# A change to a kernel

A Trainium2 kernel in raw Bass. Each change is traced through the code before it is run; then its result is given, and at the end why.

## The inputs

From the reference program:

~~~python
kernel_name = 'mk_xattn_ffn_d1_seqx_r4_b34ea5'
~~~

The reference program's inputs, by name, type and shape:

~~~text
x: float32 [8, 256, 256]
ctx_1024: float32 [8, 77, 256]
L0_xattn_ln_gamma: float32 [256]
L0_xattn_ln_beta: float32 [256]
L0_xattn_w_q: float32 [256, 1024]
L0_xattn_w_kv: float32 [256, 2048]
L0_xattn_w_out: float32 [1024, 256]
L0_xattn_b_out: float32 [256]
L0_xattn_gate: float32 [1]
L0_ffn_w_gate: int32 [768, 256]
L0_ffn_w_up: int32 [768, 256]
L0_ffn_w_down: int32 [256, 768]
~~~

## The kernel

This version passes the check below. Parts that the changes do not touch are left out, as marked.

~~~python
from contextlib import ExitStack
import concourse.bass as bass
from concourse import mybir
F32 = mybir.dt.float32
F32R = mybir.dt.float32r
I32 = mybir.dt.int32
ACT = mybir.ActivationFunctionType
ALU = mybir.AluOpType
AXIS_X = mybir.AxisListType.X
P = 128
BANK = 512
HEADS = 16
# ... lines 13 to 26 stand in the diff
ACT_FIRST = "Ta C0 C1 E2 O0 X E3 C2 WO C3 Tb E0 O1 E1 Y0 Y1".split()
POOL_FIRST = "P2 Ta X P3 WO B Tb P0 P1 XS2".split()
ACT_FILLS = "Y0 Y1".split()
PE_END = "O0.7 O1.7 G5.7 p0 p1 xa xb g0 q0 q1 g1 g2 g3 g4 g5 d0 d1 e0 e1".split()
PE_IN_PIECES = "D0.7 D1.7".split()
ACT_END = ("E3.7 t0.7 t1.7 t2.7 h0.7 C2.7 t3.7 h1.7 C3.7 h2.7 t4.7 h3.7 O1.7 h4.7 xa t5.7 xb h5.7 "
           "t0.8 t1.8 h0.8 t2.8 h1.8 t3.8 h2.8 t4.8 h3.8 t5.8 h4.8 h5.8").split()
DVE_END = ("Z3.7 H0.7 H1.7 H2.7 H3.7 H4.7 O1.7 R0.7 na0 na1 na2 na3 na4 na5 na6 na7 na8 na9 na10 na11 R1.7 nb0 nb1 la nb2 nb3 "
           "nb4 nb5 nb6 nb7 nb8 nb9 nb10 nb11 lb xa H5.7 xb H0.8 Y0.7 H1.8 Y1.7 H2.8 H3.8 H4.8 H5.8 Y0.8 Y1.8").split()
POOL_END = "P3.7 h0.7 h1.7 B.7 h2.7 h3.7 h4.7 h5.7 h0.8 h1.8 h2.8 h3.8 h4.8 h5.8".split()
PE_START = "v0 XT v1 v2 v3 S0 v4 FL S1 v5 v6 v7 v8 v9".split()
ACT_START = "Ta X v0 v1 v2 v3 Tb v4 E0 v5 TG E1 v6 v7 v8 v9".split()
DVE_START = "LN B0 B1 B2 BC M0 BR s4 M1 Z0 Z1 s5 s6 s7 BI".split()
# ... lines 40 to 46 stand in the diff
EXACT = 4096.0
KEYS_WHOLE = 64
QUANT = 1.0 / 127.0
def xattn_ffn_kernel(nc, x, ctx_in, ln_gamma, ln_beta, w_q, w_kv, w_out, b_out, gate,
                     w_gate, w_up, w_down, out):
    B, S, D = x.shape
    K = ctx_in.shape[1]
    INNER = w_q.shape[1]
    DH = INNER // HEADS
    HID = w_gate.shape[0]
    DC = D // P
    NT = S // P
    IC = INNER // P
    FC = HID // P
    HK = HEADS * K
    HG = HEADS // 2
# ... lines 63 to 67 left out
    SCALE = DH ** -0.5
    NU = 2 * NT
    GK = HG * K
    BK = HB * K
    Q = NT * P
    WP = 4
    WK_AT = (0, 1, 2, 4, 6, IC)
    VS = 4
    LN_STEPS = 2 + 9
    X_STEPS = 4 + 12
    HALVES = 2
    HR = HG // HALVES
    NEW = K - KEYS_WHOLE
    ROOMS = 2
# ... lines 82 to 88 stand in the diff
    ctx_rows = ctx_in.rearrange("b k d -> (b k) d")
    v_scratch = nc.dram_tensor("v_scratch", (CR, INNER), F32, kind="Internal").ap()
    whole, weights_in, parts_in, before_loop = ExitStack(), ExitStack(), ExitStack(), ExitStack()
    with whole:
        def sem(name):
            return whole.enter_context(nc.semaphore(name))
        def sb(name, shape, dt=F32, where=whole):
            return where.enter_context(nc.sbuf_tensor(name, shape, dt))
# ... lines 97 to 114 left out
        with weights_in:
# ... lines 116 to 118 left out
            wo_raw = sb("wo_raw", [P, IC, D], where=weights_in)
# ... lines 120 to 152 left out
        v_whole = sb("v_whole", [P, 2, HR * DH])
        v_rest = sb("v_rest", [P, 2, HR * DH])
# ... lines 155 to 157 left out
        pt = sb("pt", [P, HR + 1, Q])
        rest = sb("rest", [P, ROOMS, P])
        sb("pt_gap", [P, (HG - HR - 1) * Q - ROOMS * P])
        o_hi = sb("o_hi", [P, IC, Q], F32R)
        o_lo = sb("o_lo", [P, IC, Q], F32R)
# ... lines 163 to 182 left out
        ps = whole.enter_context(nc.psum_tensor("ps", [P, 8, BANK], F32))
        ps_p = ps[:, 4:6, :]
        s_in = {n: sem(f"in_{n}") for n in "wq wv wo wg wu wd small".split()}
# ... lines 186 to 203 left out
        xln_in, xres_in, v_in, y_out = sem("xln_in"), sem("xres_in"), sem("v_in"), sem("y_out")
# ... lines 205 to 210 left out
        olo_done, x2lo_done, gated, hid_done = sem("olo_done"), sem("x2lo_done"), sem("gated"), sem("hid_done")
        x1_done, stat_done, ln_step, x1hat_done = sem("x1_done"), sem("stat_done"), sem("ln_step"), sem("x1hat_done")
        aggr_done, spare_cleared = sem("aggr_done"), sem("spare_cleared")
        consts_set = sem("consts_set")
        xhat_done, y_done = sem("xhat_done"), sem("y_done")
        exp_done, ohi_done = sem("exp_done"), sem("ohi_done")
        pt_copied, pt_rest_copied = sem("pt_copied"), sem("pt_rest_copied")
        thi_done, tanh_done, hhi_done = sem("thi_done"), sem("tanh_done"), sem("hhi_done")
        x2hi_done, xn_done, xnhi_done = sem("x2hi_done"), sem("xn_done"), sem("xnhi_done")
# ... lines 220 to 233 stand in the diff
                    m = stand_in[n]
                    return (s_act, by_act[m]) if m in by_act else (s_dve, by_dve[m])
                if not (isinstance(b, int) and b == 0):
                    if n == "X1T":
                        return x2lo_done, b
                    if n[0] == "G":
                        return hid_done, FC * (b - 1) + k + 1
                    if n[0] == "D":
                        return y_done, NT * (b - 1) + k + 1
                at -= len(MISC_BANKS)
            return None
        def wait(eng, s, value):
            if isinstance(value, int) and value <= 0:
# ... lines 247 to 249 left out
        for step in "k0 k1 k2 w0 w1 k3 k4 w2 w3 k5 k6 k7".split():
            jobs += [("k" if step[0] == "k" else "wq", int(step[1:]))]
        jobs += [("t", i, n, c) for i in range(IC) for n in range(2) for c in range(DC)]
        first_t, last_t = jobs.index(("t", 0, 0, 0)), len(jobs) - 1
        first_v = len(jobs)
        jobs += [("v", r, n) for r in range(RC) for n in range(2)]
        last_v = len(jobs) - 1
        first_f = len(jobs)
        stand_in = {n: first_f + i for i, n in enumerate(m for m in PE_ORDER if m == "X1T" or m[0] in "GD")}
        copied_at = {"X1" if n == "X1T" else ("H" if n[0] == "G" else "Y") + n[1]: m for n, m in stand_in.items()}
        jobs += [(w, f) for w in ("wg", "wu", "wd") for f in range(FC // 2)]
        other = MISC_BANKS[0]
        def banks_of(n):
# ... lines 263 to 265 left out
            if j[0] == "k":
                at = 2 * ((j[1] + 1) % 3) if j[1] > 0 else 6
# ... lines 268 to 270 left out
            if j[0] == "t":
                at = 2 * ((n - first_t) % 4)
                return [at, at + 1]
            if j[0] == "v":
                at = V_BANKS[n - first_v]
                return [other if at is None else at]
            return [bank[{m: n for n, m in stand_in.items()}[n]]]
        def job_of(token):
            if token[0] == "v":
                return first_v + int(token[1:])
        act_t = {first_t + i for i in range(4 * IC) if str(i % 16) in ACT_TS}
        both = [n for n in range(first_t)]
        act_jobs = both + sorted(act_t) + [job_of(s) for s in ACT_START if job_of(s) is not None]
        dve_jobs = both + [n for n in range(first_t, first_v) if n not in act_t]
        dve_jobs += [job_of(s) for s in DVE_START if job_of(s) is not None]
        act_jobs += [copied_at[s] for s in ACT_FILLS]
        dve_jobs += [copied_at[s] for s in DVE_ORDER if s in copied_at and s not in ACT_FILLS]
        by_act = {n: i + 1 for i, n in enumerate(act_jobs)}
        by_dve = {n: i + 1 for i, n in enumerate(dve_jobs)}
        holder, before = {}, []
# ... lines 291 to 293 left out
        def evacuated(eng, n):
            if n in by_act:
                eng.wait_ge(s_act, by_act[n])
            if n in by_dve:
                eng.wait_ge(s_dve, by_dve[n])
# ... lines 299 to 302 left out
        def score_bank(b, u, r):
            return SCORE_BANKS[(2 * NU * b + 2 * u + r) % len(SCORE_BANKS)]
        def last(b):
            return isinstance(b, int) and b == B
        def hid_of(b, f):
            return t_all[:, 0, f, 0:Q] if last(b) else hid[:, f % 2, :]
# ... lines 309 to 315 stand in the diff
            if last(b):
                return ps[:, LAST_DOWN_BANKS[t], 0:D]
            return ps[:, FORMER_DOWN_BANK if b == B - 1 and t == 0 else bank[f"D{t}"], 0:D]
        def x1t_psum(t):
            return ps[:, LAST_X1T_BANKS[t], 0:DC * P].rearrange("p (c q) -> p c q", c=DC)
        def rows(r):
            return min(P, CR - r * P)
        def psum_of(n):
            j, b = jobs[n], banks_of(n)[0]
            if j[0] == "ctx":
                return ps[:, b, 0:DC * P].rearrange("p (c r) -> p c r", c=DC)[:, :, 0:rows(j[1])]
            if j[0] == "v":
                return ps[0:rows(j[1]), b, :]
            if j[0] == "k":
                return ps[:, b:b + 2, 0:HC]
            if j[0] == "t":
                return ps[:, b:b + 2, 0:HC].rearrange("p e (b k) -> p e b k", k=K)
            return ps[:, b, :].rearrange("p (c r) -> p c r", c=2)
# ... lines 334 to 407 left out
        def _(sp):
            def weights_in_place(i):
                if i == 1:
                    sp.wait_ge(s_wol, 1)
                if i == 2:
                    sp.wait_ge(s_ln, 2 * X_STEPS)
                for f in range(FC // 2):
                    evacuated(sp, first_f + i * FC // 2 + f)
                sp.dma_start((wg, wu, wd)[i][:].bitcast(F32), (wg_t, wu_t, wd_t)[i][:]).then_inc(s_wf[i], 16)
            def load_res(b):
                if isinstance(b, int) and b == 0:
                    sp.wait_ge(s_job, last_v + 1)
                if isinstance(b, int) and b == 1:
                    sp.wait_ge(s_wf[0], 16)
                if not (isinstance(b, int) and b < 2):
                    sp.wait_ge(y_out, 16 * (b - 1))
                sp.dma_start(residual_of(b), x_dram[:, b]).then_inc(xres_in, 16)
            def load_ln(n):
                if n < B:
                    sp.wait_ge(xhat_done, NT * n)
                    sp.dma_start(x_ln[:], x_dram[:, n]).then_inc(xln_in, 16)
            def store(b):
                if last(b):
                    for t in range(NT):
                        sp.wait_ge(y_done, NT * (b - 1) + t + 1)
                        sp.dma_start(out_dram[:, b - 1, t], residual_of(b, 1)[:, t]).then_inc(y_out, 16)
                    return
                sp.wait_ge(y_done, NT * b)
                sp.dma_start(out_dram[:, b - 1], residual_of(b, 1)).then_inc(y_out, 16)
            def load_v_whole(n):
                if isinstance(n, int) and n == 1:
                    weights_in_place(0)
                    weights_in_place(1)
                    for s in s_vrow:
                        sp.wait_ge(s, 16)
                if isinstance(n, int) and n == 0:
                    sp.wait_ge(v_zeroed, 1)
                wait(sp, pv_done, 2 * n)
                v_rows = v_scratch.rearrange("(b k) n -> b k n", k=K)[n]
                whole_keys = (slice(NEW, K), slice(0, KEYS_WHOLE))
                for r in range(HALVES):
                    half = slice(r * KEYS_WHOLE, (r + 1) * KEYS_WHOLE)
                    sp.dma_start(v_whole[half].rearrange("k g (j d) -> k (g j) d", d=DH),
                                 v_rows[whole_keys[r]].rearrange("k (h r d) -> k r h d", r=HALVES, d=DH)[:, r]).then_inc(v_in, 16)
            def load_v_rest(n, r, heads=range(HR)):
                v_rows = v_scratch.rearrange("(b k) n -> b k n", k=K)[n]
# ... lines 454 to 461 stand in the diff
                    load_v_rest(n, r)
            w_kv_rows = w_kv.rearrange("(c p) n -> p c n", p=P)
            whole_rows = ctx_rows[0:(RC - 1) * P, :].rearrange("(r p) d -> p r d", p=P)
            sp.dma_start(ctx_raw[:, 0:CTX_FIRST, :], whole_rows[:, 0:CTX_FIRST, :]).then_inc(s_ctx[0], 16)
            for i in range(WP):
                cols = slice(i * INNER // WP, (i + 1) * INNER // WP)
                sp.dma_start(wk_raw[:, :, cols], w_kv_rows[:, :, cols]).then_inc(s_wk[i], 16)
                if i == 0:
                    sp.dma_start(ctx_raw[:, CTX_FIRST:RC - 1, :], whole_rows[:, CTX_FIRST:RC - 1, :]).then_inc(s_ctx[1], 16)
                    sp.dma_start(ctx_raw[0:rows(RC - 1), RC - 1, :], ctx_rows[(RC - 1) * P:CR, :]).then_inc(s_ctx[1], 16)
            sp.dma_start(wq_raw[:], w_q.rearrange("(c p) n -> p c n", p=P)).then_inc(s_in["wq"], 16)
            def load_room(b):
                sp.dma_start(x_room(b), x_dram[:, b]).then_inc(s_xs[(b - 1) % 4], 16)
            sp.dma_start(x_ln[:], x_dram[:, 0]).then_inc(xln_in, 16)
            for b in range(1, FIRST_X):
                load_room(b)
            sp.dma_start(wv_raw[:], w_kv_rows[:, :, INNER:2 * INNER]).then_inc(s_in["wv"], 16)
            for name, raw, w in (("wg", wg_raw, w_gate), ("wu", wu_raw, w_up), ("wd", wd_raw, w_down)):
                sp.dma_start(raw[:].bitcast(I32), w.rearrange("(r p) n -> p r n", p=P)).then_inc(s_in[name], 16)
            load_room(4)
            sp.dma_start(gamma[:], ln_gamma.rearrange("(c p) -> p c", p=P),
                          allow_slow_non_contiguous=True).then_inc(s_in["small"], 16)
            sp.dma_start(beta[:], ln_beta.rearrange("(c p) -> p c", p=P),
                          allow_slow_non_contiguous=True).then_inc(s_in["small"], 16)
            sp.dma_start(tgate[:], gate.rearrange("(a n) -> a n", a=1).to_broadcast([P, 1])).then_inc(s_in["small"], 16)
            sp.dma_start(bias[:], b_out.rearrange("(a n) -> a n", a=1).to_broadcast([P, D])).then_inc(s_in["small"], 16)
            for b in range(5, B):
# ... lines 489 to 509 stand in the diff
                    load_v_rest(0, 0, range(HR - 2))
                if r == 3:
                    load_v_rest(0, 0, range(HR - 2, HR))
                    load_v_rest(0, 1)
            stages = {"RES": ("now", load_res), "LN": ("next", lambda n: load_ln(n + 1)), "WD": ("first", weights_in_place, 2),
                      "OUT": ("ffn", store), "V": ("next", load_v)}
# ... lines 516 to 518 left out
            sp.wait_ge(y_out, 16 * (B - 1 + NT))
        @block.tensor
        def _(pe):
            mm = nc.tensor.matmul
            def first_keys(o, ws):
                pe.wait_ge(s_wkh, 1)
                for n2 in range(2):
                    cols = slice(n2 * HC, (n2 + 1) * HC)
                    rows_read = (HC - 1) // P if n2 == 0 else RC - 1
                    pe.wait_ge(s_act, by_act[rows_read])
                    for c in range(DC):
                        mm(o[:, n2, :], wk_hi[:, c, ws], ct_hi[:, c, cols], start=c == 0, stop=False)
                    if n2 == 0:
                        pe.wait_ge(s_wkl, 1)
                    for c in range(DC):
                        mm(o[:, n2, :], wk_lo[:, c, ws], ct_hi[:, c, cols], start=False, stop=False)
            def last_of_first_keys(o, ws):
                for n2 in range(2):
                    cols = slice(n2 * HC, (n2 + 1) * HC)
# ... lines 538 to 541 left out
            def job(n):
# ... lines 543 to 556 left out
                if kind == "k":
# ... lines 558 to 561 left out
                    elif i in WK_AT:
                        pe.wait_ge(s_wkl, WK_AT.index(i) + 1)
# ... lines 564 to 571 left out
                if kind == "wq":
                    if j[1] == 0:
                        pe.wait_ge(s_in["wq"], 16)
# ... lines 575 to 579 left out
                if kind == "t":
                    i, half, c = j[1:]
# ... lines 582 to 601 left out
                if kind in ("wg", "wu", "wd"):
                    if j[1] == 0:
                        which = ("wg", "wu", "wd").index(kind)
                        pe.wait_ge(s_float[which], 1)
                        if which > 0:
                            pe.wait_ge(s_large[which - 1], 1)
# ... lines 608 to 618 left out
            def warm_up(at, times):
                for _ in range(times):
                    mm(ps[:, at, 0:P], tanh_g[:, 0, 0:P], tanh_g[:, 0, 0:P], start=True, stop=True)
            def transpose_largest():
                pe.wait_ge(s_row, 1)
                pe.wait_ge(xn_done, DC)
                nc.tensor.transpose(ps[0:1, bank["XT"], 0:P], largest_row[:], ident[:]).then_inc(s_rows, 1)
# ... lines 626 to 628 left out
            for n in range(first_v):
                job(n)
            def claim(b, name):
                if isinstance(b, int) and b < 0:
                    return
                user = last_user(b, name)
                if user:
                    pe.wait_ge(*user)
            def scores(b, u):
                g, t = divmod(u, NT)
                if u == 0:
# ... lines 640 to 647 stand in the diff
                    wait(pe, sub_done, 2 * NU * b + 2 * u + r + 1 - len(SCORE_BANKS))
                    cols = slice((g * HG + r * HB) * K, (g * HG + (r + 1) * HB) * K)
                    for c in range(DC):
                        mm(o, xn_hi[:, c, qs], t_hi[:, c, cols], start=c == 0, stop=False)
                    if t == 0 and r == 0:
                        pe.wait_ge(tlo_done, 2 * b + g + 1)
                    for c in range(DC):
                        mm(o, xn_hi[:, c, qs], t_lo[:, c, cols], start=False, stop=False)
                    if u == 0 and r == 0:
                        pe.wait_ge(xnlo_done, b + 1)
                    for c in range(DC):
                        ins = mm(o, xn_lo[:, c, qs], t_hi[:, c, cols], start=False, stop=c == DC - 1)
                    ins.then_inc(scores_done, 1)
            def transpose_probs(b, g, t):
                u = NT * g + t
                pe.wait_ge(probs_done, NU * b + u + 1)
                if isinstance(b, int) and b == 0 and u == 0:
                    for at in (4, 5):
                        evacuated(pe, last_v - V_BANKS[::-1].index(at))
                if t == 0:
                    wait(pe, olo_done, NU * b + 2 * g)
                else:
                    pe.wait_ge(pt_copied, NU * b + u)
                for j in range(HR):
                    ins = nc.tensor.transpose(ps_p[:, 0, j * P:(j + 1) * P], probs[:, u, j * NEXT + NEW:j * NEXT + NEW + P], ident[:])
                ins.then_inc(pt_done, 1)
                pe.wait_ge(rest_done, NU * b + u + 1)
                nc.tensor.transpose(ps_p[:, 1, t * P:(t + 1) * P], rest[:, (NU * b + u) % ROOMS, :], ident[:]).then_inc(pt_rest_done, 1)
            def values(b, g):
                pe.wait_ge(pt_copied, NU * b + NT * (g + 1))
# ... lines 678 to 693 stand in the diff
                if isinstance(n, int) and n == 0:
                    evacuated(pe, last_t)
                if isinstance(n, int) and n == 1:
                    pe.wait_ge(s_flag, 1)
                claim(n - 1, "XT")
                for c in range(DC):
                    for t in range(NT):
                        ins = nc.tensor.transpose(ps[:, bank["XT"], c * Q + t * P:c * Q + (t + 1) * P],
                                                  x_hat[:, t, c * P:(c + 1) * P], ident[:])
                ins.then_inc(xt_done, 1)
            def transpose_x1(b):
                pe.wait_ge(x1hat_done, NT * b)
                for c in range(DC):
                    for t in range(NT):
                        ins = nc.tensor.transpose(ps[:, bank["X1T"], c * Q + t * P:c * Q + (t + 1) * P],
# ... lines 709 to 719 left out
            def gate_up(b, f, general):
# ... lines 721 to 724 left out
                claim(b, f"G{f}")
                fs = slice(f * P, (f + 1) * P)
                o = gate_up_psum(b, f)
                for w, at in ((wg, 0), (wu, Q)):
                    for x2 in (x2_hi, x2_lo):
                        if f == 0 and at == 0 and x2 is x2_lo:
                            pe.wait_ge(x2lo_done, b)
                        for c in range(DC):
                            ins = mm(o[:, at:at + Q], whole(w[:, c, fs], general), whole(x2[:, c, :], general),
                                     start=x2 is x2_hi and c == 0, stop=x2 is x2_lo and c == DC - 1)
                ins.then_inc(gu_done, 1)
# ... lines 736 to 742 stand in the diff
                if LAST_BANKS[f] == FORMER_DOWN_BANK:
                    pe.wait_ge(y_done, NT * (B - 2) + 1)
                fs = slice(f * P, (f + 1) * P)
                o = gate_up_psum(B, f)
                for w, at in ((wg, 0), (wu, Q)):
                    for x2 in (x2_hi, x2_lo):
                        if f == 0 and w is wg and x2 is x2_lo:
                            pe.wait_ge(x2lo_done, B + 1)
                        for c in range(DC):
                            ins = mm(o[:, at:at + Q], whole(w[:, c, fs], general), whole(x2[:, c, :], general),
                                     start=x2 is x2_hi and c == 0, stop=x2 is x2_lo and c == DC - 1)
                ins.then_inc(gu_done, 1)
            def down_piece(b, t, first, end, general):
                if b == B and t == 1 and first == 0:
                    pe.wait_ge(y_done, NT * (B - 1))
                if b == B - 1 and t == 1 and first == 0:
                    pe.wait_ge(x1_done, NT * (B - 1) + 1)
                o = down_psum(b, t)
                ts = slice(t * P, (t + 1) * P)
                for f in range(first, end):
                    if t == 0:
                        pe.wait_ge(hhi_done, FC * (b - 1) + f + 1)
                    mm(o, whole(h_hi[:, f, ts], general), whole(wd[:, f, :], general), start=f == 0, stop=False)
                    if t == 0:
                        pe.wait_ge(hlo_done, FC * (b - 1) + f + 1)
                    ins = mm(o, whole(h_lo[:, f, ts], general), whole(wd[:, f, :], general), start=False, stop=f == FC - 1)
                if end == FC:
                    ins.then_inc(down_done, 1)
            def down(b, t, general):
                if t == 0:
                    pe.wait_ge(s_wf[2], 16)
                claim(b, f"D{t}")
                o = ps[:, bank[f"D{t}"], 0:D]
                ts = slice(t * P, (t + 1) * P)
                for f in range(FC):
                    if t == 0:
                        pe.wait_ge(hhi_done, FC * (b - 1) + f + 1)
                    mm(o, whole(h_hi[:, f, ts], general), whole(wd[:, f, :], general), start=f == 0, stop=False)
                    if t == 0:
                        pe.wait_ge(hlo_done, FC * (b - 1) + f + 1)
                    ins = mm(o, whole(h_lo[:, f, ts], general), whole(wd[:, f, :], general), start=False, stop=f == FC - 1)
                ins.then_inc(down_done, 1)
            def project(b, t):
                if isinstance(b, int) and b == 0 and t == 0:
                    pe.wait_ge(s_wol, 1)
                claim(b, f"O{t}")
# ... lines 789 to 800 stand in the diff
                stages = {"X1T": ("ffn", transpose_x1), "XT": ("next", transpose_x)}
                for u in range(NU):
                    stages[f"S{u}"] = ("next" if u < HOISTED else "now", scores, u)
                    stages[f"T{u}"] = ("now", transpose_probs, u // NT, u % NT)
                for t in range(NT):
                    stages[f"V{t}"] = ("now", values, t)
                    stages[f"D{t}"] = ("ffn", down, t, general)
                    stages[f"O{t}"] = ("now", project, t)
                for f in range(FC):
                    stages[f"G{f}"] = ("ffn", gate_up, f, general)
                stages["job"], stages["fill"] = job, lambda name: job(stand_in[name])
                for t in range(NT):
                    stages["x" + "ab"[t]] = ("start", transpose_x1_tile, t)
                    stages[f"p{t}"] = ("start", down_piece, B - 1, t, 0, FC - 1, general)
                    stages[f"q{t}"] = ("start", down_piece, B - 1, t, FC - 1, FC, general)
                    stages[f"d{t}"] = ("start", down_piece, B, t, 0, FC - 1, general)
                    stages[f"e{t}"] = ("start", down_piece, B, t, FC - 1, FC, general)
                for f in range(FC):
# ... lines 819 to 824 left out
            with pe.If(inexact_here < 1):
                first_round(PE_ORDER, stages_of(False))
                other_rounds(PE_ORDER, stages_of(False), PE_END + PE_IN_PIECES)
                finish(PE_END, stages_of(False))
            with pe.Else():
                first_round(PE_ORDER, stages_of(True))
                other_rounds(PE_ORDER, stages_of(True), PE_END + PE_IN_PIECES)
                finish(PE_END, stages_of(True))
        @block.scalar
        def _(act):
            def copy(n):
                act.wait_ge(s_job, n + 1)
                if n < first_t:
                    for part in parts(n):
                        ins = nc.scalar.copy(part[1], part[0])
                    ins.then_inc(s_act, 1)
                else:
                    if jobs[n][0] == "v" and jobs[n][1] == VS:
                        act.wait_ge(s_vrow[v_slot(VS)], 16)
                    nc.scalar.copy(target(n), psum_of(n)).then_inc(s_act, 1)
            def wk_part(i):
                cols = slice(WK_AT[i] * P, WK_AT[i + 1] * P)
# ... lines 847 to 853 stand in the diff
                if jobs[n][0] == "k" and jobs[n][1] < 3:
                    wk_part(jobs[n][1] + 2)
                if n < first_v:
                    copy(n)
                if jobs[n] == ("ctx", 0):
                    wk_part(0)
                if jobs[n] == ("ctx", RC - 1):
                    wk_part(1)
            def tanh_of_gate():
                act.wait_ge(s_in["small"], 64)
                nc.scalar.activation(tgate[:], tgate[:], ACT.Tanh).then_inc(s_tgate, 1)
            def exponentials(b, u):
                act.wait_ge(sub_done, 2 * (NU * b + u + 1))
                nc.scalar.activation(probs[:, u, :], probs[:, u, :], ACT.Exp, scale=SCALE).then_inc(exp_done, 1)
            def copy_pt(b, g, t):
                u = NT * g + t
                act.wait_ge(pt_done, NU * b + u + 1)
                if t == 0:
                    wait(act, pv_done, 2 * b + g)
                    if isinstance(b, int) and b == 0 and g == 0:
# ... lines 874 to 876 left out
                nc.scalar.copy(pt[:, 0:HR, t * P:(t + 1) * P],
                               ps_p[:, 0, :].rearrange("k (j q) -> k j q", j=HR)).then_inc(pt_copied, 1)
                if t == NT - 1:
                    act.wait_ge(pt_rest_done, NU * b + u + 1)
                    nc.scalar.copy(pt[:, HR, :], ps_p[:, 1, 0:Q]).then_inc(pt_rest_copied, 1)
            def copy_o(b, g):
                act.wait_ge(pv_done, 2 * b + g + 1)
                for i in range(2):
                    n = 2 * g + i
                    if n == 0:
                        wait(act, proj_done, NT * b)
                        if isinstance(b, int) and b == 0:
# ... lines 889 to 896 stand in the diff
                    act.wait_ge(s_dve, max(by_dve[m] for m in by_dve if m <= last_t))
                    act.wait_ge(s_act, max(by_act[m] for m in by_act if m <= last_t))
                if not (isinstance(n, int) and n == 0):
                    act.wait_ge(scores_done, 2 * (NU * (n - 1) + NT * (g + 1)))
                    act.wait_ge(tlo_done, 2 * (n - 1) + g + 1)
                nc.scalar.copy(t_hi[:, :, g * GK:(g + 1) * GK],
                               t_all[:, :, n, g * GK:(g + 1) * GK]).then_inc(thi_done, 1)
            def affine_x(n):
                act.wait_ge(xt_done, n + 1)
                if isinstance(n, int) and n == 0:
                    act.wait_ge(s_in["small"], 64)
                if not (isinstance(n, int) and n == 0):
                    act.wait_ge(xnhi_done, n)
                    act.wait_ge(xnlo_done, n)
                for c in range(DC):
                    nc.scalar.activation(xn[:, c, :], ps[:, bank["XT"], c * Q:(c + 1) * Q], ACT.Identity,
                                         scale=gamma[:, c:c + 1], bias=beta[:, c:c + 1]).then_inc(xn_done, 1)
                act.wait_ge(xn_done, DC * (n + 1))
                if not (isinstance(n, int) and n == 0):
                    act.wait_ge(scores_done, 2 * NU * n)
                nc.scalar.copy(xn_hi[:], xn[:]).then_inc(xnhi_done, 1)
            def split_x2(b):
                act.wait_ge(x2t_done, b)
                nc.scalar.copy(x2_hi[:], ps[:, bank["X1T"], :].rearrange("p (c q) -> p c q", c=DC)).then_inc(x2hi_done, 1)
            def split_x2_tile(t):
                act.wait_ge(x2t_done, B + t)
                nc.scalar.copy(x2_hi[:, :, tile(t)], x1t_psum(t)).then_inc(x2hi_done, 1)
            def tanh(b, f):
                act.wait_ge(gu_done, FC * (b - 1) + f + 1)
                if f >= 2 and not last(b):
                    act.wait_ge(gated, FC * (b - 1) + f - 1)
                nc.scalar.activation(tanh_of(b, f), gate_up_psum(b, f)[:, 0:Q], ACT.Tanh,
                                     scale=QUANT / 2).then_inc(tanh_done, 1)
            def split_h(b, f):
                if b == 1 and f == 0:
                    act.wait_ge(s_wf[2], 16)
                act.wait_ge(hid_done, FC * (b - 1) + f + 1)
                nc.scalar.copy(h_hi[:, f, :], hid_of(b, f)).then_inc(hhi_done, 1)
# ... lines 935 to 955 left out
        def _(pool):
# ... lines 957 to 962 left out
            for i in range(len(WK_AT) - 1):
                cols = slice(WK_AT[i] * P, WK_AT[i + 1] * P)
                pool.wait_ge(s_wkh, i + 1)
                nc.gpsimd.tensor_tensor(wk_lo[:, :, cols], wk_raw[:, :, cols], wk_hi[:, :, cols].bitcast(F32),
                                        ALU.subtract).then_inc(s_wkl, 1)
            pool.wait_ge(s_in["wv"], 16)
            nc.gpsimd.tensor_copy(wv_hi, wv_raw[:]).then_inc(s_wvh, 1)
            pool.wait_ge(s_wvh, 1)
            nc.gpsimd.tensor_tensor(wv_lo, wv_raw[:], wv_hi.bitcast(F32), ALU.subtract).then_inc(s_wvl, 1)
# ... lines 972 to 977 left out
            def x_scales(first, end):
                pool.wait_ge(consts_set, 3)
                pool.wait_ge(s_aggr, NT * end)
                at = slice(NT * first, NT * end)
                step(nc.gpsimd.tensor_copy(mean1[:, at], mv1[:, at, 0]))
                step(nc.gpsimd.tensor_scalar(var1[:, at], mv1[:, at, 1], 1.0 + EPS, EPS * EPS, ALU.mult, ALU.add))
                rsqrt(step, rstd1[:, at], var1[:, at], half1[:, at], tmp1[:, at])
                assert steps[0] % X_STEPS == 0
            def to_float(i):
                name, raw = (("wg", wg_raw), ("wu", wu_raw), ("wd", wd_raw))[i]
                pool.wait_ge(s_in[name], 16)
                nc.gpsimd.tensor_copy(raw[:], raw[:].bitcast(I32)).then_inc(s_float[i], 1)
            def wout_lo():
                pool.wait_ge(s_woh, 1)
                nc.gpsimd.tensor_tensor(wo_lo[:], wo_raw[:], wo_hi[:].bitcast(F32), ALU.subtract).then_inc(s_wol, 1)
            def zero_rest():
                pool.wait_ge(s_job, last_t + 1)
                nc.gpsimd.memset(v_rest[:], 0.0).then_inc(v_zeroed, 1)
            def zero_ends():
# ... lines 997 to 999 left out
                nc.gpsimd.memset(rest[:], 0.0).then_inc(rest_zeroed, 1)
            def normalise(b, u):
                pool.wait_ge(rec_done, NU * b + u + 1)
                n = NU * b + u
                pairs = probs[:, u, :].rearrange("p (j c) -> p j c", c=NEXT)
                whole = pairs[:, :, NEW:NEW + P].rearrange("p j (r k) -> p j r k", r=HALVES)
                scale = total[:, u, :].rearrange("p (j r) -> p j r", r=HALVES).unsqueeze(3)
                nc.gpsimd.tensor_tensor(whole, whole, scale.to_broadcast([P, HR, HALVES, KEYS_WHOLE]),
                                        ALU.mult).then_inc(probs_done, 1)
                if n == 0:
                    pool.wait_ge(rest_zeroed, 1)
# ... lines 1011 to 1018 stand in the diff
                cols = slice(g * GK, (g + 1) * GK)
                nc.gpsimd.tensor_tensor(t_lo[:, :, cols], t_all[:, :, n, cols], t_hi[:, :, cols].bitcast(F32),
                                        ALU.subtract).then_inc(tlo_done, 1)
            def split_xn(n):
                pool.wait_ge(xnhi_done, n + 1)
                nc.gpsimd.tensor_tensor(xn_lo[:], xn[:], xn_hi[:].bitcast(F32), ALU.subtract).then_inc(xnlo_done, 1)
            def split_h(b, f):
                if b == 1 and f == 0:
                    pool.wait_ge(s_wf[2], 16)
                pool.wait_ge(hhi_done, FC * (b - 1) + f + 1)
                nc.gpsimd.tensor_tensor(h_lo[:, f, :], hid_of(b, f), h_hi[:, f, :].bitcast(F32),
                                        ALU.subtract).then_inc(hlo_done, 1)
            def bias_x(b):
                if isinstance(b, int) and b == 0:
# ... lines 1033 to 1038 left out
            for u in range(NU):
                stages[f"P{u}"] = ("next" if u < HOISTED else "now", normalise, u)
            for f in range(FC):
                stages[f"h{f}"] = ("ffn", split_h, f)
            stages["XS"], stages["XS2"] = ("start", x_scales, 0, FIRST_X), ("first", x_scales, FIRST_X, B)
            stages["WO"] = ("first", wout_lo)
# ... lines 1045 to 1052 left out
        def _(dve):
            nc.vector.memset(tanh_g[:, 0, 0:P], 0.0).then_inc(s_warm, 1)
            def copy(n):
                dve.wait_ge(s_job, n + 1)
                if n < first_t:
                    dve.wait_ge(s_act, by_act[n])
                    for psum, hi, lo in parts(n):
                        ins = nc.vector.tensor_tensor(lo, psum, hi.bitcast(F32), ALU.subtract)
                    ins.then_inc(s_dve, 1)
                else:
                    nc.vector.tensor_copy(target(n), psum_of(n)).then_inc(s_dve, 1)
# ... lines 1064 to 1089 left out
            def exactness():
                dve.wait_ge(s_rows, 1)
                nc.vector.reduce_max(largest_of_all[:], ps[0:1, bank["XT"], 0:P], AXIS_X).then_inc(s_flag, 1)
# ... lines 1093 to 1100 left out
            def maxima(b, u):
                half = 2 * (NU * b + u)
                psum = [ps[:, score_bank(b, u, r), 0:BK].rearrange("p (h k) -> p h k", k=K) for r in range(2)]
                heads = [slice(r * HB, (r + 1) * HB) for r in range(2)]
                for r in range(2):
                    dve.wait_ge(scores_done, half + r + 1)
                    if b > 0:
                        dve.wait_ge(sub_done, half + r + 1 - 2 * NU)
                    nc.vector.reduce_max(top[:, u, heads[r]], psum[r], AXIS_X).then_inc(max_done, 1)
                if b > 0:
                    dve.wait_ge(rest_done, NU * (b - 1) + u + 1)
                for r in range(2):
                    dve.wait_ge(max_done, half + r + 1)
                    nc.vector.tensor_tensor(
                        probs[:, u, r * BK:(r + 1) * BK].rearrange("p (h k) -> p h k", k=K), psum[r],
                        top[:, u, heads[r]].unsqueeze(2).to_broadcast([P, HB, K]),
                        ALU.subtract).then_inc(sub_done, 1)
            def sums(b, u):
                dve.wait_ge(exp_done, NU * b + u + 1)
                if not (isinstance(b, int) and b == 0):
                    dve.wait_ge(probs_done, NU * (b - 1) + u + 1)
                nc.vector.reduce_sum(total[:, u, :], probs[:, u, :].rearrange("p (h k) -> p h k", k=K),
                                     AXIS_X).then_inc(sum_done, 1)
                dve.wait_ge(sum_done, NU * b + u + 1)
                nc.vector.reciprocal(total[:, u, :], total[:, u, :]).then_inc(rec_done, 1)
            def split_o(b, g):
                for i in range(2):
                    n = 2 * g + i
# ... lines 1129 to 1137 stand in the diff
                                        x2_hi[:].bitcast(F32), ALU.subtract).then_inc(x2lo_done, 1)
            def hidden(b, f):
                n = FC * (b - 1) + f
                dve.wait_ge(tanh_done, n + 1)
                if f >= 2 and not last(b):
                    dve.wait_ge(hlo_done, n - 1)
                nc.vector.scalar_tensor_tensor(hid_of(b, f), tanh_of(b, f), 1.0,
                                               gate_up_psum(b, f)[:, 0:Q], ALU.add, ALU.mult).then_inc(gated, 1)
                dve.wait_ge(gated, n + 1)
                nc.vector.tensor_tensor(hid_of(b, f), hid_of(b, f), gate_up_psum(b, f)[:, Q:2 * Q],
                                        ALU.mult).then_inc(hid_done, 1)
            def normalise_x(n):
# ... lines 1150 to 1152 left out
                if not (isinstance(n, int) and n == 0):
                    dve.wait_ge(xt_done, n)
                for t in range(NT):
                    col = NT * n + t
                    at = slice(col, col + 1) if isinstance(n, int) else bass.ds(col, 1)
                    nc.vector.tensor_scalar(x_hat[:, t, :], x_ln[:, t, :], mean1[:, at], rstd1[:, at],
                                            ALU.subtract, ALU.mult).then_inc(xhat_done, 1)
# ... lines 1160 to 1196 left out
            def normalise_x1(b):
# ... lines 1198 to 1200 left out
                for t in range(NT):
                    nc.vector.tensor_scalar(x1_hat[:, t, :], residual_of(b)[:, t, :], mv[:, t, 0:1], rstd[:, t:t + 1],
                                            ALU.subtract, ALU.mult).then_inc(x1hat_done, 1)
# ... lines 1204 to 1226 left out
            def normalise_x1_tile(t):
                dve.wait_ge(ln_step, LN_STEPS * (B + t))
                nc.vector.tensor_scalar(x1_hat[:, t, :], residual_of(B, 1)[:, t, :], mv[:, t, 0:1], rstd[:, t:t + 1],
                                        ALU.subtract, ALU.mult).then_inc(x1hat_done, 1)
            def split_x2_tile(t):
                dve.wait_ge(x2hi_done, B + t)
                nc.vector.tensor_tensor(x2_lo[:, :, tile(t)], x1t_psum(t), x2_hi[:, :, tile(t)].bitcast(F32),
                                        ALU.subtract).then_inc(x2lo_done, 1)
# ... lines 1235 to 1280 left out
~~~

## The check

Each version is built for the chip and then run in the instruction-level simulator with its race detector on. The run must end, and the outputs must be finite and agree with the reference within bounds. A version can fail by a data race, a semaphore race, a deadlock, NaN or inf, wrong values, a read of memory that it has not written, or a refusal by the build. The simulator fills memory that was never written with NaN and refuses most reads of bytes that still belong to an earlier tile. The race detector takes semaphore waits and drains, with what follows from them, as order. Queue order serves between TensorE's matmuls and transposes, except in the row-tile case below; on another engine it does not order a compute instruction's write after an earlier compute instruction's read, whatever the distance. It also counts as data races, when nothing orders them, two engines on one PSUM bank and 32-partition quadrant, reads included; two matmuls from different row tiles of one tiling mode into one bank and quadrant; and two Pool instructions in which different Q7 cores both read or both write the same 16 partitions, the cores being counted from each operand's start partition. A wait on an engine's compute instruction covers its earlier compute instructions. Most reads of SBUF or PSUM bytes last written under another tensor's name are refused, padding included.

## Change 1, to the kernel above

~~~diff
--- before.py
+++ after.py
@@ -13,14 +13,16 @@
 EPS = 1e-5
 RSQRT_SEED = 0x5F3759DF
 HOISTED = 2
-MISC_BANKS = (6, 7, 3)
-SCORE_BANKS = (0, 1, 2)
-LAST_BANKS = (4, 5, 7, 6, 0, 1)
-LAST_X1T_BANKS = (0, 2)
-LAST_DOWN_BANKS = (2, 3)
+MISC_BANKS = (6, 7, 2)
+SCORE_BANKS = (0, 1)
+VALUE_BANKS = (3, 4, 5)
+LAST_BANKS = (4, 5, 2, 6, 0, 1)
+LAST_X1T_BANKS = (0, 3)
+LAST_DOWN_BANKS = (3, 7)
+FORMER_GATE_BANK = 6
 FORMER_DOWN_BANK = 1
 PE_ORDER = "T0 S2 T1 X1T S3 V0 XT G0 G1 G2 T2 G3 S0 T3 G4 G5 V1 S1 O0 O1 D0 D1".split()
-DVE_ORDER = "LN1 M2 LN Z2 X1 M3 O0 H0 Z3 H1 H2 M0 H3 H4 O1 Z0 H5 M1 R0 Z1 R1 AG Y0 Y1".split()
+DVE_ORDER = "LN1 M2 Z2 LN X1 M3 O0 H0 Z3 H1 H2 M0 H3 H4 O1 Z0 H5 M1 R0 Z1 R1 AG Y0 Y1".split()
 ACT_ORDER = "Ta C0 C1 E2 X1 O0 X WO t0 t1 E3 t2 h0 C2 Tb t3 h1 C3 h2 t4 E0 h3 O1 h4 t5 h5 E1".split()
 POOL_ORDER = "P2 Ta X h0 P3 B WO h1 h2 h3 h4 Tb P0 h5 P1 XS2".split()
 SP_ORDER = "RES V LN WD OUT".split()
@@ -40,7 +42,7 @@
 POOL_START = "XS F0 F1 F2 VZ Ta X Tb RZ P0 P1".split()
 ACT_TS = "1 3 5 6 8 10 12 13 15".split()
 STATS_AFTER = "k2 w0 w1 k3 k4 w2 t2 t3".split()
-V_BANKS = (4, 5, None, 2, 3, 4, 5, 4, 3, None)
+V_BANKS = (4, 5, None, 3, 7, 4, 5, 4, 3, None)
 FIRST_X = 4
 CTX_FIRST = 3
 WARM_UP = 9
@@ -82,7 +84,8 @@
     NEXT = HALVES * K
     assert KEYS_WHOLE + NEW == K
     V_LOADS = HALVES + HG
-    assert HALVES * KEYS_WHOLE == P and 0 < HR * NEW <= KEYS_WHOLE
+    REST = P // HR
+    assert HALVES * KEYS_WHOLE == P and 0 < HALVES * NEW <= REST and 1 + len(VALUE_BANKS) == HR
     assert HB * K <= BANK and DC == 2 and NT == 2 and 2 * DH == P and RC == VS + 1 and K <= P
     x_dram = x.rearrange("b (t p) d -> p b t d", p=P)
     out_dram = out.rearrange("b (t p) d -> p b t d", p=P)
@@ -220,14 +223,19 @@
         probs_done, rest_done = sem("probs_whole_done"), sem("probs_rest_done")
         tlo_done, hlo_done = sem("tlo_done"), sem("hlo_done")
         xres_biased, xnlo_done = sem("xres_biased"), sem("xnlo_done")
-        shared = [n for n in PE_ORDER if n in ("X1T", "XT", "G0", "G1", "G2", "G3", "G4", "G5", "D0", "D1", "O0", "O1")]
+        shared = [n for n in PE_ORDER if n in ("X1T", "XT", "V0", "V1", "G0", "G1", "G2", "G3", "G4", "G5", "D0", "D1", "O0", "O1")]
         bank = {n: MISC_BANKS[i % len(MISC_BANKS)] for i, n in enumerate(shared)}
         def last_user(b, name):
             at = shared.index(name) - len(MISC_BANKS)
             while at >= 0:
                 n, k = shared[at], int(shared[at][1]) if shared[at][1].isdigit() else 0
+                if n == "G5" and isinstance(b, int) and b == B - 1:
+                    at -= len(MISC_BANKS)
+                    continue
                 if n == "XT" and not (isinstance(b, int) and b >= B - 1):
                     return xn_done, DC * (b + 2)
+                if n[0] == "V":
+                    return olo_done, NU * b + 2 * k + 1
                 if n[0] == "O" and not (isinstance(b, int) and b == B):
                     return x1_done, NT * b + k + 1
                 if isinstance(b, int) and b == 0 and n in stand_in:
@@ -309,7 +317,16 @@
         def tanh_of(b, f):
             return t_all[:, 1, f, 0:Q] if last(b) else tanh_g[:, f % 2, :]
         def gate_up_psum(b, f):
-            return ps[:, LAST_BANKS[f], :] if last(b) else ps[:, bank[f"G{f}"], :]
+            if last(b):
+                return ps[:, LAST_BANKS[f], :]
+            return ps[:, FORMER_GATE_BANK if b == B - 1 and f == FC - 1 else bank[f"G{f}"], :]
+        def value_bank(g, j):
+            return bank[f"V{g}"] if j == 0 else VALUE_BANKS[j - 1]
+        def value_psum(g, i):
+            at = bank[f"V{g}"] if i == 0 else VALUE_BANKS[0]
+            return ps[:, at:at + (1 if i == 0 else HR - 1), 0:Q]
+        def value_chunks(g, i):
+            return slice(HR * g, HR * g + 1) if i == 0 else slice(HR * g + 1, HR * (g + 1))
         def tile(t):
             return slice(t * P, (t + 1) * P)
         def down_psum(b, t):
@@ -454,8 +471,8 @@
                 by_head = v_rows.rearrange("k (g j r d) -> k r j g d", g=2, r=HALVES, d=DH)
                 rest_keys = (slice(0, NEW), slice(KEYS_WHOLE, K))
                 for j in heads:
-                    first = r * KEYS_WHOLE + j * NEW
-                    sp.dma_start(v_rest[first:first + NEW, :, j * DH:(j + 1) * DH], by_head[rest_keys[r], r, j]).then_inc(v_in, 16)
+                    first, e = j * REST + r * NEW, (r + j) % 2
+                    sp.dma_start(v_rest[first:first + NEW, :, e * DH:(e + 1) * DH], by_head[rest_keys[r], r, j]).then_inc(v_in, 16)
             def load_v(n):
                 load_v_whole(n)
                 for r in range(HALVES):
@@ -489,21 +506,21 @@
                 sp.wait_ge(s_stat, NT * (b - 3))
                 load_room(b)
             sp.wait_ge(s_job, last_t + 1)
-            out_rows = w_out.rearrange("(g n e r d) m -> e g r d n m", g=2, e=2, r=HALVES, d=DH)
+            out_rows = w_out.rearrange("(i j r d) m -> j r d i m", j=2, r=HALVES, d=DH)
+            wo_pairs = wo_raw.rearrange("p (i j) m -> p j i m", j=2)
             def load_wo(*which):
-                for i in which:
+                for j in which:
                     for e in range(2):
-                        sp.dma_start(wo_raw[e * DH:(e + 1) * DH, 2 * i:2 * i + 2, :],
-                                     out_rows[e, i // HALVES, i % HALVES]).then_inc(s_in["wo"], 16)
+                        sp.dma_start(wo_pairs[e * DH:(e + 1) * DH, j], out_rows[j, (e + j) % 2]).then_inc(s_in["wo"], 16)
             load_ln(1)
-            load_wo(0, 1, 2)
+            load_wo(0)
             for r in range(RC):
                 for n in range(2):
                     evacuated(sp, first_v + 2 * r + n)
                 sp.dma_start(v_scratch[r * P:r * P + rows(r), :],
                              v_out[0:rows(r), v_slot(r), :]).then_inc(s_vrow[r], 16)
                 if r == 0:
-                    load_wo(3)
+                    load_wo(1)
                 if r == 1:
                     sp.wait_ge(s_vrow[0], 16)
                     load_v_whole(0)
@@ -640,8 +657,6 @@
                     pe.wait_ge(xnhi_done, b + 1)
                 if t == 0:
                     pe.wait_ge(thi_done, 2 * b + g + 1)
-                if isinstance(b, int) and b == 0 and u == 1:
-                    evacuated(pe, first_v + V_BANKS.index(SCORE_BANKS[2]))
                 qs = slice(t * P, (t + 1) * P)
                 for r in range(2):
                     o = ps[:, score_bank(b, u, r), 0:BK]
@@ -678,16 +693,22 @@
                 pe.wait_ge(pt_rest_copied, 2 * b + g + 1)
                 if g == 0:
                     pe.wait_ge(v_in, 16 * V_LOADS * (b + 1))
-                for pair in range(2):
-                    for keys in (v_whole, v_rest):
-                        for e in range(2):
-                            j = 2 * pair + e
-                            at = j if keys is v_whole else HR
-                            for r in range(HALVES):
-                                half = slice(r * KEYS_WHOLE, r * KEYS_WHOLE + (KEYS_WHOLE if keys is v_whole else HR * NEW))
-                                ins = mm(ps_p[e * DH:(e + 1) * DH, r, pair * Q:(pair + 1) * Q],
-                                         keys[half, g, j * DH:(j + 1) * DH], pt[half, at, :],
-                                         start=keys is v_whole, stop=keys is v_rest)
+                if isinstance(b, int) and b == 0 and g == 0:
+                    evacuated(pe, last_v)
+                claim(b, f"V{g}")
+                for turn in range(2):
+                    for r in range(HALVES):
+                        for j in range(HR):
+                            if (j // 2 + j + r) % 2 == turn:
+                                e = (r + j) % 2
+                                half = slice(r * KEYS_WHOLE, (r + 1) * KEYS_WHOLE)
+                                mm(ps[e * DH:(e + 1) * DH, value_bank(g, j), 0:Q],
+                                   v_whole[half, g, j * DH:(j + 1) * DH], pt[half, j, :], start=True, stop=False)
+                for e in range(2):
+                    for j in range(HR):
+                        part = slice(j * REST, j * REST + HALVES * NEW)
+                        ins = mm(ps[e * DH:(e + 1) * DH, value_bank(g, j), 0:Q],
+                                 v_rest[part, g, e * DH:(e + 1) * DH], pt[part, HR, :], start=False, stop=True)
                 ins.then_inc(pv_done, 1)
             def transpose_x(n):
                 pe.wait_ge(xhat_done, NT * (n + 1))
@@ -736,7 +757,7 @@
             def gate_up_last(f, general):
                 if f == 0:
                     pe.wait_ge(x2hi_done, B + 1)
-                if LAST_BANKS[f] == bank["G5"]:
+                if LAST_BANKS[f] == FORMER_GATE_BANK:
                     pe.wait_ge(hid_done, FC * (B - 1))
                 if LAST_BANKS[f] == bank["O1"]:
                     pe.wait_ge(x1_done, NT * B)
@@ -789,12 +810,12 @@
                 o = ps[:, bank[f"O{t}"], 0:D]
                 ts = slice(t * P, (t + 1) * P)
                 for i in range(IC):
-                    if t == 0 and i % 2 == 0:
-                        pe.wait_ge(ohi_done, NU * b + i // 2 + 1)
+                    if t == 0 and i % HR < 2:
+                        pe.wait_ge(ohi_done, NU * b + 2 * (i // HR) + i % HR + 1)
                     mm(o, o_hi[:, i, ts], wo_hi[:, i, :], start=i == 0, stop=False)
                     mm(o, o_hi[:, i, ts], wo_lo[:, i, :], start=False, stop=False)
-                    if t == 0 and i % 2 == 0:
-                        pe.wait_ge(olo_done, NU * b + i // 2 + 1)
+                    if t == 0 and i % HR < 2:
+                        pe.wait_ge(olo_done, NU * b + 2 * (i // HR) + i % HR + 1)
                     ins = mm(o, o_lo[:, i, ts], wo_hi[:, i, :], start=False, stop=i == IC - 1)
                 ins.then_inc(proj_done, 1)
             def stages_of(general):
@@ -847,7 +868,7 @@
                 act.wait_ge(s_wk[WK_AT[i] * WP // IC], 16)
                 nc.scalar.copy(wk_hi[:, :, cols], wk_raw[:, :, cols]).then_inc(s_wkh, 1)
             def wout_hi():
-                act.wait_ge(s_in["wo"], 16 * 4 * HALVES)
+                act.wait_ge(s_in["wo"], 16 * 4)
                 act.wait_ge(s_job, last_v + 1)
                 nc.scalar.copy(wo_hi[:], wo_raw[:]).then_inc(s_woh, 1)
             for n in act_jobs:
@@ -889,8 +910,7 @@
                             for row in range(RC):
                                 if v_slot(row) >= 2:
                                     act.wait_ge(s_vrow[row], 16)
-                    nc.scalar.copy(o_hi[:, 2 * n:2 * n + 2, :],
-                                   ps_p[:, i, :].rearrange("p (i q) -> p i q", i=2)).then_inc(ohi_done, 1)
+                    nc.scalar.copy(o_hi[:, value_chunks(g, i), :], value_psum(g, i)).then_inc(ohi_done, 1)
             def split_t(n, g):
                 if isinstance(n, int) and n == 0:
                     act.wait_ge(s_job, last_t + 1)
@@ -1011,8 +1031,8 @@
                 wait(pool, pt_rest_done, n + 1 - ROOMS)
                 at = probs[:, u, :]
                 ends = bass.AP(at.tensor, at.offset, [at.ap[0], [NEXT, HR], [NEXT - NEW, HALVES], [1, NEW]])
-                to = rest[:, n % ROOMS, :].rearrange("p (r k) -> p r k", r=HALVES)[:, :, 0:HR * NEW]
-                nc.gpsimd.tensor_tensor(to.rearrange("p r (j k) -> p j r k", k=NEW), ends,
+                to = rest[:, n % ROOMS, :].rearrange("p (j k) -> p j k", j=HR)[:, :, 0:HALVES * NEW]
+                nc.gpsimd.tensor_tensor(to.rearrange("p j (r k) -> p j r k", r=HALVES), ends,
                                         scale.to_broadcast([P, HR, HALVES, NEW]), ALU.mult).then_inc(rest_done, 1)
             def split_t(n, g):
                 pool.wait_ge(thi_done, 2 * n + g + 1)
@@ -1129,9 +1149,8 @@
                     dve.wait_ge(ohi_done, NU * b + n + 1)
                     if n == 0:
                         wait(dve, proj_done, NT * b)
-                    nc.vector.tensor_tensor(o_lo[:, 2 * n:2 * n + 2, :],
-                                            ps_p[:, i, :].rearrange("p (i q) -> p i q", i=2),
-                                            o_hi[:, 2 * n:2 * n + 2, :].bitcast(F32), ALU.subtract).then_inc(olo_done, 1)
+                    nc.vector.tensor_tensor(o_lo[:, value_chunks(g, i), :], value_psum(g, i),
+                                            o_hi[:, value_chunks(g, i), :].bitcast(F32), ALU.subtract).then_inc(olo_done, 1)
             def split_x2(b):
                 dve.wait_ge(x2hi_done, b)
                 nc.vector.tensor_tensor(x2_lo[:], ps[:, bank["X1T"], :].rearrange("p (c q) -> p c q", c=DC),
~~~

### Trace

1. Hunks in order.
   - MISC_BANKS becomes (6,7,2) and SCORE_BANKS (0,1). VALUE_BANKS (3,4,5) and FORMER_GATE_BANK 6 are new. LAST_* banks move, and `LN` and `Z2` swap in DVE_ORDER.
   - V_BANKS uses 3 and 7 in place of 2 and 3.
   - REST = P // HR arrives with new asserts.
   - `shared` gains V0 and V1. `last_user` skips G5 in round B-1 and returns `olo_done` for V.
   - gate_up_psum is altered; value_bank, value_psum and value_chunks are new.
   - v_rest is placed at rows j*REST + r*NEW, column half e. w_out rows go through `wo_pairs`, with 4 DMAs in place of 8.
   - A wait leaves `scores`. `values` is rewritten, as are the gate_up_last condition, the project waits, the wout_hi count, copy_o, the `rest` layout and split_o.

2. Banks. `shared` is X1T V0 XT G0 G1 G2 G3 G4 G5 V1 O0 O1 D0 D1.
   - Bank 6: X1T, G0, G3, V1, D0.
   - Bank 7: V0, G1, G4, O0, D1.
   - Bank 2: XT, G2, G5, O1.
   - Scores own 0 and 1. Values use 3, 4, 5 plus 7 or 6, with ps_p on 4 and 5.

3. Do claims cover each reuse inside a round? G1 follows V0: `olo_done, NU * b + 2 * k + 1` gives 4b+1, and split_o's i=0 chunk, which lies in bank 7, is increment 4b+1. D0 follows V1 at 4b+3, again the i=0 chunk. V1 follows G3 by hid_done. D1 follows O0 by x1_done NT*b+1. O1 follows G5. Each matches.

4. Does X1T or V0 overtake the previous round's D0 or D1, since `last_user` returns None there? In round 0 the copies of the D stand-ins are on ACT (ACT_FILLS). T1 waits `pt_copied, NU * b + u`, a later ACT instruction, and precedes X1T. In later rounds Y0 and Y1 end the DVE order, and X1T waits x1hat_done from a later DVE instruction. V0 follows X1T. Closed. XT in bank 2 follows O1's reader R1; it waits xhat_done, written by DVE in the next round. Closed.

5. Start-up. V_BANKS puts v4 in 7, v7 in 4, v6 in 5 and v8 in 3. `evacuated(pe, last_v)` waits for v9's copy. All v jobs stand in ACT_START and none in DVE_START, so one wait covers all. T0's lookup on the reversed tuple gives v7 for bank 4 and v6 for bank 5. XT n=0 now takes bank 2 and waits for last_t; bank 2's last t job is index 29, 29 % 16 = 13, an ACT job like 31 (15). Covered. XT n=1 waits s_flag after FL's read.

6. Scores. With two banks, score i waits for sub_done ≥ i-1, so the sub of score i-2 is done. This is the same bank, and 8b is even. The removed wait guarded bank 2, which scores no longer touch; the first use of 0 and 1 follows thi_done, behind ACT's waits on all t copies. Can the tighter ring deadlock? S2 needs M1 of the round before. S3 needs M2, ahead of Z2 and LN. S0' needs M3, which needs S3 and, through X1, X1T, both earlier on PE. S1' needs M0', which follows H2. At the start S1 needs M0, which needs S0 and, ahead of it on DVE, LN, B0 to B2 and BC. No cycle.

7. The LN/Z2 swap. Z2 needs E2, behind C0 and C1 on ACT. Those need T0 and T1, ahead of X1T and XT on PE. No cycle through LN.

8. Value arithmetic. Whole: bank j gets r=0 and r=1 at e=(r+j)%2, so each (bank, e) receives exactly one start=True matmul. `(j // 2 + j + r) % 2 == turn` visits each (r, j) once. Rest: rows j*32 to j*32 + 2*NEW, with half r in column half (r+j)%2 and the other column half zero from the full memset. Contracting both halves therefore adds only the wanted r. The new `rest` view lists j, then r, then k, the same order as the rows. Numerically sound, and pt rows past 2*NEW are not read.

9. w_out order. Chunk i of o holds, at partition half e, head half (e+i)%2. `wo_pairs[e * DH:..., j]` takes `out_rows[j, (e + j) % 2]` with j the chunk parity. They agree. There are 2·2 DMAs, hence 64, which matches `16 * 4`. The second pair still follows the first v evacuations. load_wo(0) now reaches chunk 6 before them; the layout of the memory under wo_raw is left out, and the printed guard s_job ≥ last_t+1 stands before all of it.

10. Are the rest matmuls a row-tile hazard? Whole ones use 64-row tiles. Rest ones start at 32j with at most 32 rows. For j=0, e=1 the whole term comes from rows 64-127 and the rest term from 0-31, in one bank and quadrant, with no semaphore between. The check names row tiles of one tiling mode, and these are two modes. Within whole, one bank's two row tiles write different quadrants. Within rest, each bank has a single row tile. By the stated rule no pair collides. The Trainium skill's TensorE page puts operand starts at 0/32/64/96 and states that matmuls complete in program order, so the last one's pv_done covers all. A detector that ordered the mode switch more strictly would object here; this stays the open risk.

11. Evacuation. copy_o i=0 reads [P,1,Q] and i=1 reads [P,3,Q] over banks 3-5. DVE waits for ohi of the same i, so the two engines touch different banks. Project waits at chunks 0, 1, 4 and 5 give 4b+1 to 4b+4. T2 waits olo 4b+2 before writing bank 4. Values wait pt_copied and pt_rest_copied before writing 4 and 5.

12. End, B=8 by the .7/.8 names.
   - G5.7 goes to bank 6 after O0.7, which waited olo_done 32, so V1 is read. O1.7 skips to G2.
   - p0 takes bank 1 after the subs. p1 takes bank 7 after x1_done of O0.
   - xb takes bank 3 after olo. g2 in bank 2 waits x1_done NT*B; g3 in bank 6 waits hid_done; g4 in bank 0 follows x2lo.
   - d0 takes bank 3 after x2lo. d1 in bank 7 waits y_done NT*(B-1).
   - H5.7 precedes xb on DVE, so g3's wait ends.

13. Stand-in jobs in round 0, such as G1 after V0 in bank 7, take their waits in left-out lines of `job`. `last_user` has a round-0 branch for them and also yields V's wait, so nothing printed shows a gap.

14. Weighing. No certain fault was found. The riskiest new access is the v_rest accumulation from 32-row tiles onto 64-row results. It is closed by the `part` slices that give each bank one rest row tile, and by the check's "one tiling mode" wording. The forecast is a pass, with a data race as the main alternative.

Verdict before the run: it passes the check (chance of passing: 72 in 100).

### Result

The version passed the check. It also gave the right result on a Trainium2 chip.

## Why change 1 passed

A near version deadlocked:

~~~text
DeadlockException: Deadlock detected!
simulate(): machine quiescent with 60 timeline(s) still parked — deadlock:
  core 0 I-250: parked on SemWait { wait: SyncWait { sync_type: semaphore, id: 182, ant_name: Some("y_done"), wait_mode: sem_ge_imm, wait_value: Some(14), wait_reg: None }, receive_overhead_ns: 0 }
  core 0 I-3042: parked on SemWait { wait: SyncWait { sync_type: semaphore, id: 173, ant_name: Some("hid_done"), wait_mode: sem_ge_imm, wait_value: Some(42), wait_reg: None }, receive_overhead_ns: 29 }
~~~

From that version to this one:

~~~diff
--- before.py
+++ after.py
@@ -230,4 +230,7 @@
             while at >= 0:
                 n, k = shared[at], int(shared[at][1]) if shared[at][1].isdigit() else 0
+                if n == "G5" and isinstance(b, int) and b == B - 1:
+                    at -= len(MISC_BANKS)
+                    continue
                 if n == "XT" and not (isinstance(b, int) and b >= B - 1):
                     return xn_done, DC * (b + 2)
~~~

The easiest place to break is the last round's out projection. `shared` now gives bank 2 to XT, G2, G5 and O1, so `last_user(7, "O1")` first steps to G5. Its answer, `FC * (b - 1) + k + 1`, is 6·6+5+1 = 42 on `hid_done`.

PE_END, however, issues "O0.7 O1.7 G5.7". The 42nd `hid_done` needs the product of G5.7, which stands behind O1.7 on the same engine. An in-order engine would wait on its own later matmul.

The added lines skip G5 when `b == B - 1`, so the claim falls to G2, value 39, issued earlier. The skip is safe because `gate_up_psum` puts G5.7 in `FORMER_GATE_BANK`, bank 6. There V1 was drained first: O0.7 waited `olo_done` up to 32. Later `gate_up_last` orders bank 6's next use by `hid_done` 42.

The near version lacks only the skip. Its message shows I-3042 parked on `hid_done` 42, likely O1.7's claim. I-250, parked on `y_done` 14, is likely `store(7)`, waiting downstream.

Before the change, `shared` put O1 three places after G4, so G5 was never its predecessor. The deciding rule, issue order against the wait, comes from the code.

The trace in hindsight. The forecast was right. Step 12 decided it: "O1.7 skips to G2", with G5.7 moved to bank 6 after `olo_done` 32. It records the skip as a bank matter and does not say that a wait on `hid_done` 42 would have stopped PE ahead of G5.7.

Step 13 rested on left-out lines of `job`, step 9 partly on the left-out layout under `wo_raw`. The pass settles step 10's doubt for this detector: rest matmuls onto 64-row results are not flagged. The correct chip result shows the accumulation worked in that run.

To carry over. When a rotation of PSUM banks is regrouped, recompute each claim's predecessor for the end order too: if the predecessor is issued later on the same engine there, the claim must not wait for it; here the claim skips it, and that use has moved to another bank.
